# A change to a kernel

A Trainium2 kernel in raw Bass. Each change is traced through the code before it is run; then its result is given, and at the end why.

## The inputs

From the reference program:

~~~python
kernel_name = 'mk_seq_preln_d1_jaxref_r4_edf942'
_drawn_inputs = setup_inputs
def setup_inputs(seed: int=0):
    np.random.seed(seed)
    _w = jnp.asarray
    def _L0_attn_setup():
        import jax, jax.numpy as jnp
        import numpy as np
        import math
        B, S, D = (8, 512, 256)
        def _trunc_normal(key, shape, fan_in, fan_out):
            std = math.sqrt(2.0 / (fan_in + fan_out))
            return jax.random.truncated_normal(key, -3.0, 3.0, shape, jnp.float32) * std
        key = jax.random.key(seed)
        kx, kq, kk, kv, ko = jax.random.split(key, 5)
        return {'in_features': jax.random.normal(kx, (B, S, D), jnp.float32), 'Wq': _trunc_normal(kq, (D, D), D, D), 'Wk': _trunc_normal(kk, (D, D), D, D), 'Wv': _trunc_normal(kv, (D, D), D, D), 'Wo': _trunc_normal(ko, (D, D), D, D)}
    _L0_attn_in = _L0_attn_setup()
    def _L0_ffn_setup():
        import jax, jax.numpy as jnp
        import numpy as np
        E = 8
        D = 256
        H = 512
        TOP_K = 2
        key = jax.random.key(seed)
        k_x, k_g, k_w1, k_w2 = jax.random.split(key, 4)
        B, S = (4, 512)
        inp = {'input': jax.random.normal(k_x, (B, S, D), dtype=jnp.float32), 'Wg': jax.random.normal(k_g, (D, E), dtype=jnp.float32) * 0.02, 'W1': jax.random.normal(k_w1, (E, D, H), dtype=jnp.float32) * 0.02, 'b1': jnp.zeros((E, H), dtype=jnp.float32), 'W2': jax.random.normal(k_w2, (E, H, D), dtype=jnp.float32) * 0.02, 'b2': jnp.zeros((E, D), dtype=jnp.float32)}
        return inp
    _L0_ffn_in = _L0_ffn_setup()
    _d = {'L0_attn_in_features': _L0_attn_in['in_features'], 'L0_attn_Wq': _L0_attn_in['Wq'], 'L0_attn_Wk': _L0_attn_in['Wk'], 'L0_attn_Wv': _L0_attn_in['Wv'], 'L0_attn_Wo': _L0_attn_in['Wo'], 'L0_ffn_Wg': _L0_ffn_in['Wg'], 'L0_ffn_W1': _L0_ffn_in['W1'], 'L0_ffn_b1': _L0_ffn_in['b1'], 'L0_ffn_W2': _L0_ffn_in['W2'], 'L0_ffn_b2': _L0_ffn_in['b2']}
    _x0 = _d['L0_attn_in_features']
    _d['L0_attn_in_features'] = jax.random.normal(jax.random.fold_in(jax.random.key(seed), 1), (1, 4096, 256), dtype=_x0.dtype)
    del _x0
    return _d
def setup_inputs(seed=0):
    import zlib
    import numpy as np
    out = dict(_drawn_inputs(seed))
    spreads = {'L0_ffn_b1': (0.0, 0.365), 'L0_ffn_b2': (0.0, 0.1)}
    factors = {}
    for name, (base, spread) in spreads.items():
        noise = np.random.default_rng([zlib.crc32(name.encode()), seed]).standard_normal(out[name].shape)
        drawn = base * np.exp(spread * noise) if base else spread * noise
        out[name] = jnp.asarray(drawn.astype(out[name].dtype))
    for name, factor in factors.items():
        out[name] = (out[name] * factor).astype(out[name].dtype)
    return out
~~~

## The kernel

This version passes the check below. Parts that the changes do not touch are left out, as marked.

~~~python
from contextlib import ExitStack
import numpy as np
import concourse.bass as bass
from concourse import mybir
F32, F32R, I32, U32 = (mybir.dt.float32, mybir.dt.float32r, mybir.dt.int32, mybir.dt.uint32)
ALU, ACT, AX = mybir.AluOpType, mybir.ActivationFunctionType, mybir.AxisListType
P = 128
S, D, E, H = 4096, 256, 8, 512
DC, HC = D // P, H // P
QB = 512
NB = S // QB
TB = QB // P
NT = S // P
NP2 = NT // 2
SCALE = 1.0 / float(np.sqrt(D))
EPS = 1e-5
LOW = -3.0e38
REGION = S + P
ZERO_TILE = E * REGION
ROW = D + 4
C_TOK, C_E1, C_GD, C_G2 = D, D + 1, D + 2, D + 3
FT = 2 * S // P + E
FU = 4
OUT_ROWS = S + P
def chunk0(qb, j):
    return 2 * qb * (qb + 1) + j * (qb + 1)
def moe_block(nc, x, wq, wk, wv, wo, wg, w1, b1, w2, b2, out):
    xg = nc.dram_tensor("xg_rows", (ZERO_TILE + P, ROW), F32, kind="Internal").ap()
# ... lines 29 to 31 left out
    with es:
        def sb(name, shape, dt=F32, stack=es):
            return stack.enter_context(nc.sbuf_tensor(name, shape, dt))
        def sem(name):
            return es.enter_context(nc.semaphore(name))
        ident = sb("ident", [P, P])
        ones = sb("ones", [P, P])
# ... lines 39 to 41 left out
        iota_e = sb("iota_e", [P, E])
        lane = sb("lane", [P, 1])
        tok_ids = sb("tok_ids", [P, NT], I32)
        wg_sb = sb("wg_sb", [P, DC, E])
        cum = sb("cum", [P, E])
        pad_row = sb("pad_row", [P, ROW])
        tile_e = sb("tile_e", [P, FT])
        tab = sb("tab", [P, 2, FT], I32)
        ends = sb("ends", [P, 2, E])
        pad_slot = sb("pad_slot", [P, E], I32)
        tmpf = sb("tmpf", [P, 4, FT])
        iota_t = sb("iota_t", [P, FT])
        at = es.enter_context(ExitStack())
        A = lambda name, shape, dt=F32: sb(name, shape, dt, at)
        xt_hi, xt_lo = (A(n, [P, DC, S], F32R) for n in ("xt_hi", "xt_lo"))
        v_hi, v_lo = (A(n, [P, NT, D], F32R) for n in ("v_hi", "v_lo"))
        wa_hi, wa_lo, wb_hi, wb_lo = (A(n, [P, DC, D], F32R) for n in ("wa_hi", "wa_lo", "wb_hi", "wb_lo"))
# ... lines 59 to 84 left out
        mask = A("mask", [P, E])
# ... lines 86 to 91 left out
        wot = s_sb[:, 1, 4 * DC * D:5 * DC * D].rearrange("p (c n) -> p c n", c=DC)
        at.close()
        ff = es.enter_context(ExitStack())
        B = lambda name, shape, dt=F32: sb(name, shape, dt, ff)
        w1_hi, w1_lo = (B(n, [P, E, DC, H], F32R) for n in ("w1_hi", "w1_lo"))
        w2_hi, w2_lo = (B(n, [P, E, HC, D], F32R) for n in ("w2_hi", "w2_lo"))
        w_raw = B("w_raw", [P, 2, 2, DC * H])
        b1_sb = B("b1_sb", [P, E, H])
        b2_sb = B("b2_sb", [P, E, D])
        xf = B("xf", [P, FU, ROW])
        fx_hi, fx_lo = (B(n, [P, 2, DC, P], F32R) for n in ("fx_hi", "fx_lo"))
        h_sb = B("h_sb", [P, 2, H])
        ht_hi, ht_lo = (B(n, [P, 2, HC, P], F32R) for n in ("ht_hi", "ht_lo"))
        y_b = B("y_b", [P, 2, D])
        y_sb = B("y_sb", [P, 2, D])
        gate = B("gate", [P, FU])
# ... lines 108 to 110 left out
        ps = es.enter_context(nc.psum_tensor("ps", [P, 8, 512], F32))
        ps_s = ps[:, 0, :]
        ps_pt = ps[:, 1:3, 0:2 * P]
        ps_o = ps[:, 3:5, 0:D]
        ps_x, ps_v, ps_r = ps[:, 5, :], ps[:, 6, :], ps[:, 7, :]
# ... lines 116 to 123 left out
        scores_ps, scores_saved, max_ready, probs_ready = map(
            sem, ("scores_ps", "scores_saved", "max_ready", "probs_ready"))
# ... lines 126 to 131 left out
        top_chain, top_ready, hot_chain, hot_ready = map(sem, ("top_chain", "top_ready", "hot_chain", "hot_ready"))
        ex_ready, rank_ps, cum_ready, slot_chain, slots_ready = map(
            sem, ("ex_ready", "rank_ps", "cum_ready", "slot_chain", "slots_ready"))
        scattered = [sem(f"scattered{i}") for i in range(4)]
        pool_chain, x_eps, row_chain, row_ready = map(sem, ("pool_chain", "x_eps", "row_chain", "row_ready"))
        counts_ps, tab_chain, tab_ready = map(sem, ("counts_ps", "tab_chain", "tab_ready"))
        padded = sem("padded")
        fw_loaded = [sem("fw_loaded0"), sem("fw_loaded1")]
        fb_loaded, fw_hi_done, fw_done = map(sem, ("fb_loaded", "fw_hi_done", "fw_done"))
        xf_loaded = [sem(f"xf_loaded{i}") for i in range(FU)]
        fx_ps, fx_hi_done, fx_done = map(sem, ("fx_ps", "fx_hi_done", "fx_done"))
        h_ps, h_done, ht_ps, ht_hi_done, ht_done = map(sem, ("h_ps", "h_done", "ht_ps", "ht_hi_done", "ht_done"))
        y_ps, y_biased, y_done, added = map(sem, ("y_ps", "y_biased", "y_done", "added"))
        meta_chain, gate_ready = sem("meta_chain"), sem("gate_ready")
        block = es.enter_context(nc.Block())
        def over_blocks(eng, body):
            body(0)
            with eng.Fori(1, NB - 1) as qb:
                body(qb)
            body(NB - 1)
# ... lines 152 to 156 left out
        def has_next(qb):
            return not (isinstance(qb, int) and qb == NB - 1)
        def tile(qb, j):
            return qb * TB + j
        def routed(qb, j, back):
            if isinstance(qb, int):
                t = tile(qb, j) - back
                return (t if t >= 0 else None), t % TB
            return tile(qb, j) - back, (j - back) % TB
        def apart(eng):
            eng.nop(nofuse=True)
        def to3(ap, n):
            return ap.rearrange("p (c n) -> p c n", n=n)
        @block.sync
        def _(sp):
            for n, w in enumerate((wq, wk, wv, wo)):
                sp.dma_start(raw[:, n], w.rearrange("(c p) n -> p c n", p=P)).then_inc(wload, 16)
            def load_pair(nb, k):
                if not (isinstance(nb, int) and nb == 0):
                    sp.wait_ge(x_normed, 2 * nb + k - 1)
                sp.dma_start(x_in[:, k], x_tiles[:, bass.ds(2 * (2 * nb + k), 2), :]).then_inc(x_loaded[k], 16)
            def load_residual(t, j):
                if not (isinstance(t, int) and t < 2):
# ... lines 180 to 182 left out
            def store_xt(nb, k):
                sp.wait_ge(xs_done, 2 * nb + k + 1)
                at_tok = bass.ds((2 * nb + k) * 2 * P, 2 * P)
                sp.dma_start(xt_hi[:, :, at_tok].bitcast(F32), xs_hi[:].bitcast(F32)).then_inc(xt_stored[k], 16)
                sp.dma_start(xt_lo[:, :, at_tok].bitcast(F32), xs_lo[:].bitcast(F32)).then_inc(xt_stored[k], 16)
            def store_x1(t, j):
                sp.wait_ge(x1_done, t + 1)
                sp.dma_start(out_tiles[:, bass.ds(t, 1), :].rearrange("p a d -> p (a d)"), x1[:, j % 2]
                             ).then_inc(x1_stored[j % 2], 16)
            load_pair(0, 0)
            load_pair(0, 1)
            sp.dma_start(wg_sb[:], wg.rearrange("(c p) e -> p c e", p=P)).then_inc(wload, 16)
            load_residual(0, 0)
            store_xt(0, 0)
            store_xt(0, 1)
            def body(qb):
                nxt = has_next(qb)
                if nxt:
                    load_pair(qb + 1, 0)
                    load_pair(qb + 1, 1)
                for j in range(TB):
                    t1, j1 = routed(qb, j, 1)
                    if nxt and j in (1, 2):
                        store_xt(qb + 1, j - 1)
                    if t1 is not None:
                        store_x1(t1, j1)
                    if nxt or j < TB - 1:
                        load_residual(tile(qb, j) + 1, (j + 1) % TB)
            over_blocks(sp, body)
            store_x1(NT - 1, TB - 1)
            sp.wait_ge(pv_done, chunk0(NB, 0))
            sp.wait_ge(probs_ready, chunk0(NB, 0))
            sp.wait_ge(slots_ready, NT)
            for k in range(4):
                sp.wait_ge(scattered[k], 32 * (NT // 4) + (16 if k == 3 else 0))
            for k in range(2):
                sp.wait_ge(x1_stored[k], 16 * (NT // 2))
            for e in range(E):
                if e >= 2:
                    sp.wait_ge(fw_done, e - 1)
                sp.dma_start(w_raw[:, e % 2, 0].rearrange("p (c n) -> p c n", c=DC),
                             w1[e].rearrange("(c p) n -> p c n", p=P)).then_inc(fw_loaded[e % 2], 16)
                sp.dma_start(w_raw[:, e % 2, 1].rearrange("p (c n) -> p c n", c=HC),
                             w2[e].rearrange("(c p) n -> p c n", p=P)).then_inc(fw_loaded[e % 2], 16)
                if e == 1:
                    sp.dma_start(b1_sb[:], b1[None, :, :].to_broadcast([P, E, H])).then_inc(fb_loaded, 16)
                    sp.dma_start(b2_sb[:], b2[None, :, :].to_broadcast([P, E, D])).then_inc(fb_loaded, 16)
            sp.wait_ge(tab_ready, 1)
            sp.wait_ge(padded, 16 * E)
            def load_rows(t, u, first):
                if not first:
                    sp.wait_ge(fx_ps, t - FU + 1)
                    sp.wait_ge(gate_ready, t - FU + 1)
                row0 = sp.value_load(tab[0:1, 1, bass.ds(t, 1)], min_val=0, max_val=ZERO_TILE)
                sp.dma_start(xf[:, u, :], xg[bass.ds(row0, P), :]).then_inc(xf_loaded[u], 16)
            for u in range(FU):
                load_rows(u, u, True)
            with sp.Fori(1, FT // FU) as r:
                for u in range(FU):
                    load_rows(r * FU + u, u, False)
            sp.wait_ge(added, 16 * FT)
        @block.tensor
        def _(pe):
            def three(dst, pairs, start=True, stop=True, check=True):
                n = 3 * len(pairs)
                k = 0
# ... lines 249 to 272 left out
            def transpose_pair(nb, k):
                p = 2 * nb + k
                pe.wait_ge(x_normed, p + 1)
                if isinstance(nb, int) and nb == 0:
                    pe.wait_ge(wstage_sb, 3) if k == 0 else pe.wait_ge(xs_done, p)
                else:
                    pe.wait_ge(q_done, 2 * nb) if k == 0 else pe.wait_ge(xs_done, p)
                for c in range(DC):
                    for a in range(2):
# ... lines 282 to 362 left out
            def routing(qb, j):
                t2, j2 = routed(qb, j, 2)
                t3, _ = routed(qb, j, 3)
                t4, _ = routed(qb, j, 4)
                t5, _ = routed(qb, j, 5)
                if t3 is not None and (not isinstance(t3, int) or t3 < NT):
                    pe.wait_ge(x2t_sb, t3 + 1)
                if t4 is not None:
                    pe.wait_ge(top_ready, t4 + 1)
                if t5 is not None:
                    pe.wait_ge(slots_ready, t5 + 1)
                if t4 is not None:
                    rank(t4)
                if t3 is not None and (not isinstance(t3, int) or t3 < NT):
                    logits(t3)
                if t2 is not None and (not isinstance(t2, int) or t2 < NT):
                    transpose_x2(t2, j2)
# ... lines 380 to 421 left out
                        queries_first(qb + 1)
                    if nxt and j == 3:
                        queries_rest(qb + 1)
            over_blocks(pe, body)
            for j in range(4):
                routing(NB, j)
            pe.wait_ge(cum_ready, NT)
            pe.wait_ge(slots_ready, NT)
            nc.tensor.matmul(ps_r[:, 0:E], ones[:], cum[:], start=True, stop=True).then_inc(counts_ps, 1)
            pe.wait_ge(tab_ready, 1)
            def transpose_rows(t, u, early):
                pe.wait_ge(xf_loaded[u], 16 * (t // FU + 1) if isinstance(t, int) else 16 * early)
                if not (isinstance(t, int) and t < 2):
                    pe.wait_ge(fx_done, t - 1)
                for c in range(DC):
                    ins = nc.tensor.transpose(ps[:, 2 + u % 2, c * P:(c + 1) * P], xf[:, u, c * P:(c + 1) * P], ident[:])
                ins.then_inc(fx_ps, 1)
            def up(t, u, e):
                pe.wait_ge(fx_done, t + 1)
                if not (isinstance(t, int) and t < 2):
                    pe.wait_ge(h_done, t - 1)
                w = lambda m, c: m[:, bass.ds(e, 1), c, :].rearrange("p a n -> p (a n)")
                three(ps[:, u % 2, :], [((fx_hi[:, u % 2, c], fx_lo[:, u % 2, c]), (w(w1_hi, c), w(w1_lo, c)))
                                        for c in range(DC)]).then_inc(h_ps, 1)
            def down(t, u, e):
                pe.wait_ge(ht_done, t + 1)
                if not (isinstance(t, int) and t < 2):
                    pe.wait_ge(y_biased, t - 1)
                w = lambda m, c: m[:, bass.ds(e, 1), c, :].rearrange("p a n -> p (a n)")
                three(ps[:, 6 + u % 2, 0:D], [((ht_hi[:, u % 2, c], ht_lo[:, u % 2, c]), (w(w2_hi, c), w(w2_lo, c)))
                                              for c in range(HC)]).then_inc(y_ps, 1)
            def transpose_h(t, u):
                pe.wait_ge(h_done, t + 1)
                if not (isinstance(t, int) and t < 2):
                    pe.wait_ge(ht_done, t - 1)
                for c in range(HC):
                    ins = nc.tensor.transpose(ps[:, 4 + u % 2, c * P:(c + 1) * P], h_sb[:, u % 2, c * P:(c + 1) * P], ident[:])
                ins.then_inc(ht_ps, 1)
            transpose_rows(0, 0, 1)
            pe.wait_ge(fw_done, E)
            def turn(t, u, r):
                e = pe.value_load(tab[0:1, 0, bass.ds(t, 1)], min_val=0, max_val=E - 1)
                up(t, u, e)
                if not (isinstance(t, int) and t == FT - 1):
                    transpose_rows(t + 1, (u + 1) % FU, r + 1 if u < FU - 1 else r + 2)
                if not (isinstance(t, int) and t == 0):
                    e_last = pe.value_load(tab[0:1, 0, bass.ds(t - 1, 1)], min_val=0, max_val=E - 1)
                    down(t - 1, (u - 1) % FU, e_last)
                transpose_h(t, u)
            for u in range(FU):
                turn(u, u, 0)
            with pe.Fori(1, FT // FU - 1) as r:
                for u in range(FU):
                    turn(r * FU + u, u, r)
            for u in range(FU):
                turn(FT - FU + u, u, FT // FU - 1)
            e = pe.value_load(tab[0:1, 0, FT - 1:FT], min_val=0, max_val=E - 1)
            down(FT - 1, FU - 1, e)
        @block.scalar
        def _(act):
            copy = nc.scalar.copy
            act.wait_ge(wstage_ps, 1)
            copy(wa_hi[:].rearrange("p c n -> p (c n)"), ps_x[:]).then_inc(wstage_hi, 1)
            act.wait_ge(wstage_ps, 2)
            copy(wot.rearrange("p c n -> p (c n)"), ps_v[:]).then_inc(wstage_sb, 1)
            act.wait_ge(wstage_ps, 3)
            copy(wb_hi[:].rearrange("p c n -> p (c n)"), ps_x[:]).then_inc(wstage_hi, 1)
            def xs_high(nb, k):
                p = 2 * nb + k
# ... lines 491 to 494 left out
                elif not (isinstance(nb, int) and nb == 0):
                    act.wait_ge(v_ps, p)
                    act.wait_ge(xt_stored[1], 32 * nb)
                copy(xs_hi[:].rearrange("p c n -> p (c n)"), ps_x[:]).then_inc(xs_hi_done, 1)
            def v_high(nb, k):
                p = 2 * nb + k
                act.wait_ge(v_ps, p + 1)
                copy(v_hi[:, bass.ds(2 * p, 2), :], to3(ps_v, D)).then_inc(v_hi_done, 1)
            def q_high_first(nb):
                act.wait_ge(q_ps, 2 * nb + 1)
                copy(q_hi[:, :, 0:P], to3(ps_x[:, 0:DC * P], P)).then_inc(q_hi_done, 1)
            def q_high_rest(nb):
                act.wait_ge(q_ps, 2 * nb + 2)
                copy(q_hi[:, 0, P:QB], ps_x[:, 0:QB - P])
                copy(q_hi[:, 1, P:QB], ps_v[:, 0:QB - P]).then_inc(q_hi_done, 1)
            def exps(n, j, src, width, col):
                if not (isinstance(n, int) and n == 0):
                    act.wait_ge(pt_ps, 2 * n)
                apart(act)
                nc.scalar.activation(probs[:, 0:width], src, ACT.Exp, bias=neg_max[:, j % 2:j % 2 + 1],
                                     scale=SCALE, accum_out=sums[:, j % 2, col]).then_inc(probs_ready, 1)
            def pt_high(n, blocks):
                if not (isinstance(n, int) and n == 0):
                    act.wait_ge(pv_done, n)
                act.wait_ge(pt_ps, 2 * n + (1 if blocks > 2 else 2))
                w = min(blocks, 2)
                copy(pt_hi[:, 0:w], to3(ps_pt[:, 0, 0:w * P], P)).then_inc(pt_hi_done, 1 if blocks > 2 else 2)
                if blocks > 2:
                    act.wait_ge(pt_ps, 2 * n + 2)
                    w = blocks - 2
                    copy(pt_hi[:, 2:2 + w], to3(ps_pt[:, 1, 0:w * P], P)).then_inc(pt_hi_done, 1)
            def routing(qb, j):
                t2, _ = routed(qb, j, 2)
                if t2 is not None and (not isinstance(t2, int) or t2 < NT):
                    act.wait_ge(x2t_ps, t2 + 1)
                    if not (isinstance(t2, int) and t2 == 0):
                        act.wait_ge(logits_ps, t2)
                    copy(x2t[:].rearrange("p c n -> p (c n)"), ps_r[:, 0:D]).then_inc(x2t_sb, 1)
            def gate_exp(qb, j):
                t3, j3 = routed(qb, j, 3)
                if t3 is not None and (not isinstance(t3, int) or t3 < NT):
                    act.wait_ge(top_ready, t3 + 1)
                    k = j3 % 2
                    if not (isinstance(t3, int) and t3 < 2):
                        act.wait_ge(row_ready, t3 - 1)
                    nc.scalar.activation(ex[:, k:k + 1], top[:, k, 0:1], ACT.Exp, bias=top[:, k, 1:2],
                                         scale=-1.0).then_inc(ex_ready, 1)
# ... lines 542 to 575 left out
                    if nxt and j == 2:
                        q_high_first(qb + 1)
                    if nxt and j == 3:
                        q_high_rest(qb + 1)
                    gate_exp(qb, j)
            over_blocks(act, body)
            for j in range(3):
                routing(NB, j)
                gate_exp(NB, j)
            for e in range(E):
                act.wait_ge(fw_loaded[e % 2], 32 * (e // 2 + 1))
                copy(w1_hi[:, e].rearrange("p c n -> p (c n)"), w_raw[:, e % 2, 0])
                copy(w2_hi[:, e].rearrange("p c n -> p (c n)"), w_raw[:, e % 2, 1]).then_inc(fw_hi_done, 1)
            def fx_high(t, u):
                act.wait_ge(fx_ps, t + 1)
                if not (isinstance(t, int) and t < 2):
                    act.wait_ge(h_ps, t - 1)
                copy(fx_hi[:, u % 2].rearrange("p c n -> p (c n)"), ps[:, 2 + u % 2, 0:D]).then_inc(fx_hi_done, 1)
            def ht_high(t, u):
                act.wait_ge(ht_ps, t + 1)
# ... lines 596 to 605 left out
            fx_high(0, 0)
            def turn(t, u):
                if not (isinstance(t, int) and t == FT - 1):
                    fx_high(t + 1, (u + 1) % FU)
                ht_high(t, u)
                if not (isinstance(t, int) and t == 0):
                    y_gated(t - 1, (u - 1) % FU)
# ... lines 613 to 621 left out
        def _(dve):
            V = nc.vector
            def low(dst, src, high):
                return V.tensor_tensor(dst, src, high.bitcast(F32), ALU.subtract)
# ... lines 626 to 696 left out
            def attention_out(t, j, n_end, half):
                k = j % 2
                dve.wait_ge(probs_ready, n_end)
                V.tensor_reduce(lsum[:, 0:1], sums[:, k, :], AX.X, ALU.add).then_inc(x1_chain, 1)
                dve.wait_ge(x1_chain, 4 * t + 1)
                V.reciprocal(lsum[:, 1:2], lsum[:, 0:1]).then_inc(x1_chain, 1)
                dve.wait_ge(x1_chain, 4 * t + 2)
                dve.wait_ge(res_loaded[k], 16 * half)
                if not (isinstance(t, int) and t < 2):
                    dve.wait_ge(x1_stored[k], 16 * (half - 1))
                dve.wait_ge(pv_done, n_end)
                V.scalar_tensor_tensor(x1[:, k], ps_o[:, k], lsum[:, 1:2], x_res[:, k], ALU.mult, ALU.add
                                       ).then_inc(x1_done, 1)
                dve.wait_ge(x1_done, t + 1)
                V.bn_stats(stat2[:], x1[:, k]).then_inc(x1_chain, 1)
                dve.wait_ge(x1_chain, 4 * t + 3)
                apart(dve)
                V.bn_aggr(mv2[:, k], stat2[:]).then_inc(x1_chain, 1)
                dve.wait_ge(x1_chain, 4 * t + 4)
                V.tensor_scalar(rstd2[:, k, 0:1], mv2[:, k, 1:2], EPS, None, ALU.add).then_inc(x1_stats, 1)
            def x2_normalise(t, j, turn4):
                k = j % 2
                dve.wait_ge(rstd2_ready, t + 1)
                if not (isinstance(t, int) and t < 4):
                    dve.wait_ge(scattered[j], 32 * turn4 + (16 if j == 3 else 0))
                V.tensor_scalar(rows[:, j, 0:D], x1[:, k], mv2[:, k, 0:1], rstd2[:, k, 1:2], ALU.subtract, ALU.mult
                                ).then_inc(x2_ready, 1)
# ... lines 724 to 745 left out
            def routing(qb, j):
                t2, _ = routed(qb, j, 2)
                t3, j3 = routed(qb, j, 3)
                t4, j4 = routed(qb, j, 4)
                live = lambda t: t is not None and (not isinstance(t, int) or t < NT)
                if live(t2) and live(t3):
                    dve.wait_ge(x2t_sb, t2 + 1)
                if live(t3):
                    choose(t3, j3)
                if t4 is not None:
                    slots(t4, j4)
# ... lines 757 to 824 left out
            body(1)
            with dve.Fori(2, NB - 1) as qb:
                body(qb)
            body(NB - 1)
            attention_out(NT - 1, TB - 1, chunk0(NB, 0), NT // 2)
            x2_normalise(NT - 1, TB - 1, NB - 1)
            for j in range(4):
                routing(NB, j)
            link_n = [0]
            def link(ins):
                link_n[0] += 1
                ins.then_inc(tab_chain, 1)
                dve.wait_ge(tab_chain, link_n[0])
            dve.wait_ge(counts_ps, 1)
            link(V.tensor_scalar(tmpf[:, 0, 0:E], ps_r[:, 0:E], lane[:, 0:1], None, ALU.add))
            V.tensor_copy(pad_slot[:], tmpf[:, 0, 0:E]).then_inc(tab_ready, 1)
            link(V.scalar_tensor_tensor(tmpf[:, 1, 0:E], iota_e[:], -float(REGION), ps_r[:, 0:E], ALU.mult, ALU.add))
            link(V.tensor_scalar(tmpf[:, 2, 0:E], tmpf[:, 1, 0:E], 1.0 / P, (P - 1.0) / P - 127.5 / 256, ALU.mult, ALU.add))
            link(V.tensor_copy(tab[:, 0, 0:E], tmpf[:, 2, 0:E]))
            link(V.tensor_copy(ends[:, 0], tab[:, 0, 0:E]))
            link(V.tensor_tensor_scan(ends[:, 1], ones[:, 0:E], ends[:, 0], 0.0, ALU.mult, ALU.add))
            link(V.memset(tmpf[:, 0:2, :], 0.0))
            for e in range(E):
                V.tensor_scalar(tmpf[:, 2, :], iota_t[:], ends[:, 1, e:e + 1], None, ALU.is_ge)
                link(V.scalar_tensor_tensor(tmpf[:, 0, :], iota_t[:], ends[:, 1, e:e + 1], tmpf[:, 0, :], ALU.is_ge, ALU.add))
                link(V.scalar_tensor_tensor(tmpf[:, 1, :], tmpf[:, 2, :], ends[:, 0, e:e + 1], tmpf[:, 1, :], ALU.mult, ALU.add))
            link(V.tensor_tensor(tmpf[:, 2, :], iota_t[:], tmpf[:, 1, :], ALU.subtract))
            link(V.tensor_scalar(tmpf[:, 2, :], tmpf[:, 2, :], float(P), None, ALU.mult))
            link(V.scalar_tensor_tensor(tmpf[:, 2, :], tmpf[:, 0, :], float(REGION), tmpf[:, 2, :], ALU.mult, ALU.add))
            link(V.tensor_scalar(tmpf[:, 2, :], tmpf[:, 2, :], float(ZERO_TILE), None, ALU.min))
            link(V.tensor_scalar(tile_e[:], tmpf[:, 0, :], E - 1.0, None, ALU.min))
            link(V.tensor_copy(tab[:, 1, :], tmpf[:, 2, :]))
            link(V.tensor_copy(tab[:, 0, :], tile_e[:]))
            V.tensor_copy(tmpf[:, 3, 0:1], tile_e[:, 0:1]).then_inc(tab_ready, 1)
            for e in range(E):
                dve.wait_ge(fw_hi_done, e + 1)
                V.tensor_tensor(w1_lo[:, e].rearrange("p c n -> p (c n)"), w_raw[:, e % 2, 0],
                                w1_hi[:, e].rearrange("p c n -> p (c n)").bitcast(F32), ALU.subtract)
                V.tensor_tensor(w2_lo[:, e].rearrange("p c n -> p (c n)"), w_raw[:, e % 2, 1],
                                w2_hi[:, e].rearrange("p c n -> p (c n)").bitcast(F32), ALU.subtract).then_inc(fw_done, 1)
            dve.wait_ge(fb_loaded, 32)
            def add_b1(t, u, e):
                dve.wait_ge(h_ps, t + 1)
                if not (isinstance(t, int) and t < 2):
                    dve.wait_ge(ht_ps, t - 1)
                V.tensor_tensor(h_sb[:, u % 2], ps[:, u % 2, :],
                                b1_sb[:, bass.ds(e, 1), :].rearrange("p a n -> p (a n)"), ALU.add).then_inc(h_done, 1)
            def fx_low(t, u):
                dve.wait_ge(fx_hi_done, t + 1)
                low(fx_lo[:, u % 2].rearrange("p c n -> p (c n)"), ps[:, 2 + u % 2, 0:D],
                    fx_hi[:, u % 2].rearrange("p c n -> p (c n)")).then_inc(fx_done, 1)
            def ht_low(t, u):
                dve.wait_ge(ht_hi_done, t + 1)
                V.scalar_tensor_tensor(ht_lo[:, u % 2].rearrange("p c n -> p (c n)"), ps[:, 4 + u % 2, :], 0.0,
                                       ht_hi[:, u % 2].rearrange("p c n -> p (c n)").bitcast(F32), ALU.max,
                                       ALU.subtract).then_inc(ht_done, 1)
            def add_b2(t, u, e):
                dve.wait_ge(y_ps, t + 1)
                if not (isinstance(t, int) and t < 2):
                    dve.wait_ge(y_done, t - 1)
                V.tensor_tensor(y_b[:, u % 2], ps[:, 6 + u % 2, 0:D],
                                b2_sb[:, bass.ds(e, 1), :].rearrange("p a n -> p (a n)"), ALU.add).then_inc(y_biased, 1)
            def expert(t):
                return dve.value_load(tab[0:1, 0, bass.ds(t, 1)], min_val=0, max_val=E - 1)
            fx_low(0, 0)
            def turn(t, u):
                add_b1(t, u, expert(t))
                if not (isinstance(t, int) and t == FT - 1):
                    fx_low(t + 1, (u + 1) % FU)
                if not (isinstance(t, int) and t == 0):
                    add_b2(t - 1, (u - 1) % FU, expert(t - 1))
                ht_low(t, u)
            for u in range(FU):
                turn(u, u)
            with dve.Fori(1, FT // FU - 1) as r:
                for u in range(FU):
                    turn(r * FU + u, u)
            for u in range(FU):
                turn(FT - FU + u, u)
            add_b2(FT - 1, FU - 1, expert(FT - 1))
        @block.gpsimd
        def _(pool):
            G = nc.gpsimd
            n = [0]
            def link(ins):
                n[0] += 1
                ins.then_inc(pool_chain, 1)
                pool.wait_ge(pool_chain, n[0])
# ... lines 913 to 916 left out
            G.memset(sums[:], 0.0).then_inc(pool_chain, 1)
            G.memset(pad_row[:], 0.0).then_inc(pool_chain, 1)
            G.memset(cum[:], 0.0).then_inc(pool_chain, 1)
            G.memset(ones[:], 1.0).then_inc(pool_chain, 1)
            n[0] = 8
            pool.wait_ge(pool_chain, 8)
# ... lines 923 to 934 left out
            G.tensor_copy(slot_f[:, 0], half_neg[:]).then_inc(consts_ready, 1)
            pool.dma_start(xg[ZERO_TILE:ZERO_TILE + P, :], pad_row[:]).then_inc(scattered[3], 16)
            def x_rsqrt(nb, k):
                p = 2 * nb + k
# ... lines 939 to 941 left out
                apart(pool)
                G.tensor_scalar(rstd[:, :, 0:1], mv[:, :, 1:2], EPS, None, ALU.add).then_inc(x_eps, 1)
                pool.wait_ge(x_eps, p + 1)
                G.tensor_tensor(rstd[:, :, 1:2], rstd[:, :, 0:1], half_neg[:].rearrange("p (a b) -> p a b", b=1), ALU.pow
# ... lines 946 to 954 left out
            def one_hots(t, j):
                k = j % 2
                pool.wait_ge(top_ready, t + 1)
                if not (isinstance(t, int) and t == 0):
                    add_choices(t - 1)
                if not (isinstance(t, int) and t < 2):
                    pool.wait_ge(slots_ready, t - 1)
                apart(pool)
                G.tensor_copy(top_f[:, k], top_i[:, k, 0:2]).then_inc(hot_chain, 1)
                pool.wait_ge(hot_chain, 3 * t + 1)
                apart(pool)
                G.tensor_copy(rows[:, j, C_E1:C_E1 + 1], top_f[:, k, 0:1])
                for c in range(2):
                    G.tensor_scalar(hot[:, k, c], iota_e[:], top_f[:, k, c:c + 1], None, ALU.is_equal
                                    ).then_inc(hot_chain, 1)
                pool.wait_ge(hot_chain, 3 * t + 3)
                G.tensor_tensor(mask[:], hot[:, k, 0], hot[:, k, 1], ALU.add).then_inc(hot_ready, 1)
            def add_choices(t):
                pool.wait_ge(rank_ps, t + 1)
                pool.wait_ge(hot_ready, t + 1)
                G.tensor_tensor(cum[:], cum[:], mask[:], ALU.add).then_inc(cum_ready, 1)
                pool.wait_ge(cum_ready, t + 1)
            def scatter(t, j):
                k = j % 2
                pool.wait_ge(slots_ready, t + 1)
                apart(pool)
                G.tensor_tensor(rows[:, j, C_G2:C_G2 + 1], ex[:, k:k + 1], den[:, 1 + k:2 + k], ALU.mult
                                ).then_inc(row_chain, 1)
                G.tensor_copy(slot_i[:, j], slot_f[:, k])
                G.tensor_copy(rows[:, j, C_TOK:C_TOK + 1].bitcast(I32), tok_ids[:, bass.ds(t, 1)])
                pool.wait_ge(row_chain, t + 1)
                apart(pool)
                G.tensor_scalar(rows[:, j, C_GD:C_GD + 1], rows[:, j, C_G2:C_G2 + 1], -2.0, 1.0, ALU.mult, ALU.add
                                ).then_inc(row_ready, 1)
                pool.wait_ge(row_ready, t + 1)
                apart(pool)
                for c in range(2):
                    G.indirect_dma_start(out=xg, out_offset=bass.IndirectOffsetOnAxis(ap=slot_i[:, j, c:c + 1].bitcast(U32), axis=0),
                                         in_=rows[:, j, :], in_offset=None).then_inc(scattered[j], 16)
            def body(qb):
                nxt = has_next(qb)
                for j in range(TB):
                    if nxt and j < 2:
                        x_rsqrt(qb + 1, j)
                    t1, j1 = routed(qb, j, 1)
                    t3, j3 = routed(qb, j, 3)
                    t4, j4 = routed(qb, j, 4)
                    if t3 is not None:
                        one_hots(t3, j3)
                    if t1 is not None:
                        x1_rsqrt(t1, j1)
                    if t4 is not None:
                        scatter(t4, j4)
            over_blocks(pool, body)
            x1_rsqrt(NT - 1, TB - 1)
            for j in range(4):
                t3, j3 = routed(NB, j, 3)
                t4, j4 = routed(NB, j, 4)
                if t3 < NT:
                    one_hots(t3, j3)
                else:
                    add_choices(NT - 1)
                scatter(t4, j4)
            pool.wait_ge(tab_ready, 1)
            for e in range(E):
                G.indirect_dma_start(out=xg, out_offset=bass.IndirectOffsetOnAxis(ap=pad_slot[:, e:e + 1].bitcast(U32), axis=0),
                                     in_=pad_row[:], in_offset=None).then_inc(padded, 16)
            for k in range(2):
                pool.wait_ge(x1_stored[k], 16 * (NT // 2))
            pool.wait_ge(tab_ready, 2)
            def read_columns(t, u, r):
                pool.wait_ge(xf_loaded[u], 16 * (r + 1))
                if not (isinstance(t, int) and t < FU):
                    pool.wait_ge(y_done, t - FU + 1)
                apart(pool)
                G.tensor_copy(dest[:, u:u + 1], xf[:, u, C_TOK:C_TOK + 1].bitcast(I32))
                G.tensor_copy(e_now[:, u:u + 1], tile_e[:, bass.ds(t, 1)]).then_inc(meta_chain, 1)
                pool.wait_ge(meta_chain, 3 * t + 1)
                apart(pool)
                G.tensor_scalar(gsel[:, u:u + 1], xf[:, u, C_E1:C_E1 + 1], e_now[:, u:u + 1], None, ALU.is_equal
                                ).then_inc(meta_chain, 1)
                pool.wait_ge(meta_chain, 3 * t + 2)
                G.tensor_tensor(gsel[:, u:u + 1], gsel[:, u:u + 1], xf[:, u, C_GD:C_GD + 1], ALU.mult).then_inc(meta_chain, 1)
                pool.wait_ge(meta_chain, 3 * t + 3)
                G.tensor_tensor(gate[:, u:u + 1], gsel[:, u:u + 1], xf[:, u, C_G2:C_G2 + 1], ALU.add).then_inc(gate_ready, 1)
            def add_rows(t, u):
                pool.wait_ge(y_done, t + 1)
# ... lines 1042 to 1045 left out
                G.indirect_dma_start(out=out, out_offset=bass.IndirectOffsetOnAxis(ap=dest[:, u:u + 1].bitcast(U32), axis=0),
                                     in_=y_sb[:, u % 2], in_offset=None, compute_op=ALU.add).then_inc(added, 16)
            def turn(t, u, r):
                read_columns(t, u, r)
                if not (isinstance(t, int) and t == 0):
                    add_rows(t - 1, (u - 1) % FU)
# ... lines 1052 to 1056 left out
            add_rows(FT - 1, FU - 1)
            pool.wait_ge(added, 16 * FT)
_INS = ["L0_attn_in_features", "L0_attn_Wq", "L0_attn_Wk", "L0_attn_Wv", "L0_attn_Wo", "L0_ffn_Wg", "L0_ffn_W1",
        "L0_ffn_b1", "L0_ffn_W2", "L0_ffn_b2"]
def kernel(**inputs):
# ... lines 1062 to 1067 left out
    for name in _INS:
        a = _np.ascontiguousarray(inputs[name])
        arrays[f"in_{name}"] = a
        args.append(nc.dram_tensor(f"in_{name}", a.shape, _mybir.dt.from_np(a.dtype), kind="ExternalInput").ap())
    args.append(nc.dram_tensor("out_0", (OUT_ROWS, D), _mybir.dt.float32, kind="ExternalOutput").ap())
# ... lines 1073 to 1076 left out
~~~

## The check

Each version is built for the chip and then run in the instruction-level simulator with its race detector on. The run must end, and the outputs must be finite and agree with the reference within bounds. A version can fail by a data race, a semaphore race, a deadlock, NaN or inf, wrong values, a read of memory that it has not written, or a refusal by the build. The simulator fills memory that was never written with NaN and refuses most reads of bytes that still belong to an earlier tile.

## Change 1, to the kernel above

~~~diff
--- before.py
+++ after.py
@@ -47,9 +47,10 @@
         pad_row = sb("pad_row", [P, ROW])
         tile_e = sb("tile_e", [P, FT])
         tab = sb("tab", [P, 2, FT], I32)
-        ends = sb("ends", [P, 2, E])
+        cnt = sb("cnt", [P, 4, E])
+        cnt_i = sb("cnt_i", [P, E], I32)
         pad_slot = sb("pad_slot", [P, E], I32)
-        tmpf = sb("tmpf", [P, 4, FT])
+        tmpf = sb("tmpf", [P, 2, FT])
         iota_t = sb("iota_t", [P, FT])
         at = es.enter_context(ExitStack())
         A = lambda name, shape, dt=F32: sb(name, shape, dt, at)
@@ -95,9 +96,9 @@
         B = lambda name, shape, dt=F32: sb(name, shape, dt, ff)
         w1_hi, w1_lo = (B(n, [P, E, DC, H], F32R) for n in ("w1_hi", "w1_lo"))
         w2_hi, w2_lo = (B(n, [P, E, HC, D], F32R) for n in ("w2_hi", "w2_lo"))
-        w_raw = B("w_raw", [P, 2, 2, DC * H])
         b1_sb = B("b1_sb", [P, E, H])
         b2_sb = B("b2_sb", [P, E, D])
+        past = B("past", [P, FT, E])
         xf = B("xf", [P, FU, ROW])
         fx_hi, fx_lo = (B(n, [P, 2, DC, P], F32R) for n in ("fx_hi", "fx_lo"))
         h_sb = B("h_sb", [P, 2, H])
@@ -135,9 +136,11 @@
         scattered = [sem(f"scattered{i}") for i in range(4)]
         pool_chain, x_eps, row_chain, row_ready = map(sem, ("pool_chain", "x_eps", "row_chain", "row_ready"))
         counts_ps, tab_chain, tab_ready = map(sem, ("counts_ps", "tab_chain", "tab_ready"))
-        padded = sem("padded")
-        fw_loaded = [sem("fw_loaded0"), sem("fw_loaded1")]
-        fb_loaded, fw_hi_done, fw_done = map(sem, ("fb_loaded", "fw_hi_done", "fw_done"))
+        pads_ready, padded = sem("pads_ready"), sem("padded")
+        w1_loaded = [sem(f"w1_loaded{e}") for e in range(E)]
+        w2_loaded = [sem(f"w2_loaded{e}") for e in range(E)]
+        fb_loaded, w1_hi_done, w2_hi_done, w1_done, w2_done = map(
+            sem, ("fb_loaded", "w1_hi_done", "w2_hi_done", "w1_done", "w2_done"))
         xf_loaded = [sem(f"xf_loaded{i}") for i in range(FU)]
         fx_ps, fx_hi_done, fx_done = map(sem, ("fx_ps", "fx_hi_done", "fx_done"))
         h_ps, h_done, ht_ps, ht_hi_done, ht_done = map(sem, ("h_ps", "h_done", "ht_ps", "ht_hi_done", "ht_done"))
@@ -189,6 +192,14 @@
                 sp.wait_ge(x1_done, t + 1)
                 sp.dma_start(out_tiles[:, bass.ds(t, 1), :].rearrange("p a d -> p (a d)"), x1[:, j % 2]
                              ).then_inc(x1_stored[j % 2], 16)
+            def load_ffn_first():
+                sp.wait_ge(scores_saved, chunk0(NB, 0))
+                for e in range(E):
+                    sp.dma_start(w1_lo[:, e].bitcast(F32), w1[e].rearrange("(c p) n -> p c n", p=P)
+                                 ).then_inc(w1_loaded[e], 16)
+                sp.dma_start(b1_sb[:], b1[None, :, :].to_broadcast([P, E, H])).then_inc(fb_loaded, 16)
+                sp.wait_ge(probs_ready, chunk0(NB - 1, TB - 1))
+                sp.dma_start(b2_sb[:], b2[None, :, :].to_broadcast([P, E, D])).then_inc(fb_loaded, 16)
             load_pair(0, 0)
             load_pair(0, 1)
             sp.dma_start(wg_sb[:], wg.rearrange("(c p) e -> p c e", p=P)).then_inc(wload, 16)
@@ -204,6 +215,8 @@
                     t1, j1 = routed(qb, j, 1)
                     if nxt and j in (1, 2):
                         store_xt(qb + 1, j - 1)
+                    if not nxt and j == TB - 1:
+                        load_ffn_first()
                     if t1 is not None:
                         store_x1(t1, j1)
                     if nxt or j < TB - 1:
@@ -211,23 +224,18 @@
             over_blocks(sp, body)
             store_x1(NT - 1, TB - 1)
             sp.wait_ge(pv_done, chunk0(NB, 0))
-            sp.wait_ge(probs_ready, chunk0(NB, 0))
-            sp.wait_ge(slots_ready, NT)
+            for e in range(E):
+                sp.dma_start(w2_lo[:, e].bitcast(F32), w2[e].rearrange("(c p) n -> p c n", p=P)
+                             ).then_inc(w2_loaded[e], 16)
+            sp.wait_ge(pads_ready, 1)
+            for e in range(E):
+                row0 = sp.value_load(pad_slot[0:1, e:e + 1], min_val=0, max_val=ZERO_TILE)
+                sp.dma_start(xg[bass.ds(row0, P), :], pad_row[:]).then_inc(padded, 16)
+            sp.wait_ge(tab_ready, 1)
             for k in range(4):
                 sp.wait_ge(scattered[k], 32 * (NT // 4) + (16 if k == 3 else 0))
             for k in range(2):
                 sp.wait_ge(x1_stored[k], 16 * (NT // 2))
-            for e in range(E):
-                if e >= 2:
-                    sp.wait_ge(fw_done, e - 1)
-                sp.dma_start(w_raw[:, e % 2, 0].rearrange("p (c n) -> p c n", c=DC),
-                             w1[e].rearrange("(c p) n -> p c n", p=P)).then_inc(fw_loaded[e % 2], 16)
-                sp.dma_start(w_raw[:, e % 2, 1].rearrange("p (c n) -> p c n", c=HC),
-                             w2[e].rearrange("(c p) n -> p c n", p=P)).then_inc(fw_loaded[e % 2], 16)
-                if e == 1:
-                    sp.dma_start(b1_sb[:], b1[None, :, :].to_broadcast([P, E, H])).then_inc(fb_loaded, 16)
-                    sp.dma_start(b2_sb[:], b2[None, :, :].to_broadcast([P, E, D])).then_inc(fb_loaded, 16)
-            sp.wait_ge(tab_ready, 1)
             sp.wait_ge(padded, 16 * E)
             def load_rows(t, u, first):
                 if not first:
@@ -425,9 +433,8 @@
             over_blocks(pe, body)
             for j in range(4):
                 routing(NB, j)
-            pe.wait_ge(cum_ready, NT)
-            pe.wait_ge(slots_ready, NT)
-            nc.tensor.matmul(ps_r[:, 0:E], ones[:], cum[:], start=True, stop=True).then_inc(counts_ps, 1)
+            nc.tensor.matmul(ps_r[:, 0:E], ones[:], mask[:], start=True, stop=False)
+            nc.tensor.matmul(ps_r[:, 0:E], ones[:], cum[:], start=False, stop=True).then_inc(counts_ps, 1)
             pe.wait_ge(tab_ready, 1)
             def transpose_rows(t, u, early):
                 pe.wait_ge(xf_loaded[u], 16 * (t // FU + 1) if isinstance(t, int) else 16 * early)
@@ -458,24 +465,30 @@
                     ins = nc.tensor.transpose(ps[:, 4 + u % 2, c * P:(c + 1) * P], h_sb[:, u % 2, c * P:(c + 1) * P], ident[:])
                 ins.then_inc(ht_ps, 1)
             transpose_rows(0, 0, 1)
-            pe.wait_ge(fw_done, E)
-            def turn(t, u, r):
-                e = pe.value_load(tab[0:1, 0, bass.ds(t, 1)], min_val=0, max_val=E - 1)
+            pe.wait_ge(w1_done, E)
+            def expert(t):
+                return pe.value_load(tab[0:1, 0, bass.ds(t, 1)], min_val=0, max_val=E - 1)
+            def turn(t, u, r, e_last):
+                e = expert(t)
                 up(t, u, e)
                 if not (isinstance(t, int) and t == FT - 1):
                     transpose_rows(t + 1, (u + 1) % FU, r + 1 if u < FU - 1 else r + 2)
                 if not (isinstance(t, int) and t == 0):
-                    e_last = pe.value_load(tab[0:1, 0, bass.ds(t - 1, 1)], min_val=0, max_val=E - 1)
+                    if isinstance(t, int) and t == 1:
+                        pe.wait_ge(w2_done, E)
                     down(t - 1, (u - 1) % FU, e_last)
                 transpose_h(t, u)
+                return e
+            e = None
             for u in range(FU):
-                turn(u, u, 0)
+                e = turn(u, u, 0, e)
             with pe.Fori(1, FT // FU - 1) as r:
+                e = expert(r * FU - 1)
                 for u in range(FU):
-                    turn(r * FU + u, u, r)
+                    e = turn(r * FU + u, u, r, e)
+            e = expert(FT - FU - 1)
             for u in range(FU):
-                turn(FT - FU + u, u, FT // FU - 1)
-            e = pe.value_load(tab[0:1, 0, FT - 1:FT], min_val=0, max_val=E - 1)
+                e = turn(FT - FU + u, u, FT // FU - 1, e)
             down(FT - 1, FU - 1, e)
         @block.scalar
         def _(act):
@@ -579,13 +592,18 @@
                         q_high_rest(qb + 1)
                     gate_exp(qb, j)
             over_blocks(act, body)
-            for j in range(3):
+            def weights_high(hi, raw_at, loaded, done, e):
+                act.wait_ge(loaded[e], 16)
+                copy(hi[:, e].rearrange("p c n -> p (c n)"), raw_at[:, e].bitcast(F32).rearrange("p c n -> p (c n)")
+                     ).then_inc(done, 1)
+            for j in range(4):
                 routing(NB, j)
-                gate_exp(NB, j)
+                if j < 3:
+                    gate_exp(NB, j)
+                for e in (2 * j, 2 * j + 1):
+                    weights_high(w1_hi, w1_lo, w1_loaded, w1_hi_done, e)
             for e in range(E):
-                act.wait_ge(fw_loaded[e % 2], 32 * (e // 2 + 1))
-                copy(w1_hi[:, e].rearrange("p c n -> p (c n)"), w_raw[:, e % 2, 0])
-                copy(w2_hi[:, e].rearrange("p c n -> p (c n)"), w_raw[:, e % 2, 1]).then_inc(fw_hi_done, 1)
+                weights_high(w2_hi, w2_lo, w2_loaded, w2_hi_done, e)
             def fx_high(t, u):
                 act.wait_ge(fx_ps, t + 1)
                 if not (isinstance(t, int) and t < 2):
@@ -828,40 +846,42 @@
             body(NB - 1)
             attention_out(NT - 1, TB - 1, chunk0(NB, 0), NT // 2)
             x2_normalise(NT - 1, TB - 1, NB - 1)
+            def weights_low(lo, hi, hi_done, done, e):
+                dve.wait_ge(hi_done, e + 1)
+                flat = lambda m: m[:, e].rearrange("p c n -> p (c n)")
+                V.tensor_tensor(flat(lo), flat(lo).bitcast(F32), flat(hi).bitcast(F32), ALU.subtract).then_inc(done, 1)
             for j in range(4):
                 routing(NB, j)
+                if j < 3:
+                    for e in (2 * j, 2 * j + 1):
+                        weights_low(w1_lo, w1_hi, w1_hi_done, w1_done, e)
             link_n = [0]
             def link(ins):
                 link_n[0] += 1
                 ins.then_inc(tab_chain, 1)
                 dve.wait_ge(tab_chain, link_n[0])
             dve.wait_ge(counts_ps, 1)
-            link(V.tensor_scalar(tmpf[:, 0, 0:E], ps_r[:, 0:E], lane[:, 0:1], None, ALU.add))
-            V.tensor_copy(pad_slot[:], tmpf[:, 0, 0:E]).then_inc(tab_ready, 1)
-            link(V.scalar_tensor_tensor(tmpf[:, 1, 0:E], iota_e[:], -float(REGION), ps_r[:, 0:E], ALU.mult, ALU.add))
-            link(V.tensor_scalar(tmpf[:, 2, 0:E], tmpf[:, 1, 0:E], 1.0 / P, (P - 1.0) / P - 127.5 / 256, ALU.mult, ALU.add))
-            link(V.tensor_copy(tab[:, 0, 0:E], tmpf[:, 2, 0:E]))
-            link(V.tensor_copy(ends[:, 0], tab[:, 0, 0:E]))
-            link(V.tensor_tensor_scan(ends[:, 1], ones[:, 0:E], ends[:, 0], 0.0, ALU.mult, ALU.add))
-            link(V.memset(tmpf[:, 0:2, :], 0.0))
+            V.tensor_copy(pad_slot[:], ps_r[:, 0:E]).then_inc(pads_ready, 1)
+            link(V.scalar_tensor_tensor(cnt[:, 0], iota_e[:], -float(REGION), ps_r[:, 0:E], ALU.mult, ALU.add))
+            link(V.tensor_scalar(cnt[:, 1], cnt[:, 0], 1.0 / P, (P - 1.0) / P - 127.5 / 256, ALU.mult, ALU.add))
+            link(V.tensor_copy(cnt_i[:], cnt[:, 1]))
+            link(V.tensor_copy(cnt[:, 2], cnt_i[:]))
+            link(V.tensor_tensor_scan(cnt[:, 3], ones[:, 0:E], cnt[:, 2], 0.0, ALU.mult, ALU.add))
+            over_t = lambda ap: ap[:, None, :].to_broadcast([P, FT, E])
+            link(V.tensor_tensor(past[:], iota_t[:, :, None].to_broadcast([P, FT, E]), over_t(cnt[:, 3]), ALU.is_ge))
+            V.tensor_reduce(tmpf[:, 0, :], past[:], AX.X, ALU.add)
+            link(V.tensor_scalar(cnt[:, 1], cnt[:, 2], -float(P), float(REGION), ALU.mult, ALU.add))
+            link(V.tensor_tensor(past[:], past[:], over_t(cnt[:, 1]), ALU.mult))
+            link(V.tensor_reduce(tmpf[:, 1, :], past[:], AX.X, ALU.add))
+            link(V.scalar_tensor_tensor(tmpf[:, 1, :], iota_t[:], float(P), tmpf[:, 1, :], ALU.mult, ALU.add))
+            V.tensor_scalar(tile_e[:], tmpf[:, 0, :], E - 1.0, None, ALU.min)
+            link(V.tensor_scalar(tmpf[:, 1, :], tmpf[:, 1, :], float(ZERO_TILE), None, ALU.min))
+            V.tensor_copy(tab[:, 1, :], tmpf[:, 1, :])
+            V.tensor_copy(tab[:, 0, :], tile_e[:]).then_inc(tab_ready, 1)
+            for e in (E - 2, E - 1):
+                weights_low(w1_lo, w1_hi, w1_hi_done, w1_done, e)
             for e in range(E):
-                V.tensor_scalar(tmpf[:, 2, :], iota_t[:], ends[:, 1, e:e + 1], None, ALU.is_ge)
-                link(V.scalar_tensor_tensor(tmpf[:, 0, :], iota_t[:], ends[:, 1, e:e + 1], tmpf[:, 0, :], ALU.is_ge, ALU.add))
-                link(V.scalar_tensor_tensor(tmpf[:, 1, :], tmpf[:, 2, :], ends[:, 0, e:e + 1], tmpf[:, 1, :], ALU.mult, ALU.add))
-            link(V.tensor_tensor(tmpf[:, 2, :], iota_t[:], tmpf[:, 1, :], ALU.subtract))
-            link(V.tensor_scalar(tmpf[:, 2, :], tmpf[:, 2, :], float(P), None, ALU.mult))
-            link(V.scalar_tensor_tensor(tmpf[:, 2, :], tmpf[:, 0, :], float(REGION), tmpf[:, 2, :], ALU.mult, ALU.add))
-            link(V.tensor_scalar(tmpf[:, 2, :], tmpf[:, 2, :], float(ZERO_TILE), None, ALU.min))
-            link(V.tensor_scalar(tile_e[:], tmpf[:, 0, :], E - 1.0, None, ALU.min))
-            link(V.tensor_copy(tab[:, 1, :], tmpf[:, 2, :]))
-            link(V.tensor_copy(tab[:, 0, :], tile_e[:]))
-            V.tensor_copy(tmpf[:, 3, 0:1], tile_e[:, 0:1]).then_inc(tab_ready, 1)
-            for e in range(E):
-                dve.wait_ge(fw_hi_done, e + 1)
-                V.tensor_tensor(w1_lo[:, e].rearrange("p c n -> p (c n)"), w_raw[:, e % 2, 0],
-                                w1_hi[:, e].rearrange("p c n -> p (c n)").bitcast(F32), ALU.subtract)
-                V.tensor_tensor(w2_lo[:, e].rearrange("p c n -> p (c n)"), w_raw[:, e % 2, 1],
-                                w2_hi[:, e].rearrange("p c n -> p (c n)").bitcast(F32), ALU.subtract).then_inc(fw_done, 1)
+                weights_low(w2_lo, w2_hi, w2_hi_done, w2_done, e)
             dve.wait_ge(fb_loaded, 32)
             def add_b1(t, u, e):
                 dve.wait_ge(h_ps, t + 1)
@@ -887,21 +907,26 @@
             def expert(t):
                 return dve.value_load(tab[0:1, 0, bass.ds(t, 1)], min_val=0, max_val=E - 1)
             fx_low(0, 0)
-            def turn(t, u):
-                add_b1(t, u, expert(t))
+            def turn(t, u, e_last):
+                e = expert(t)
+                add_b1(t, u, e)
                 if not (isinstance(t, int) and t == FT - 1):
                     fx_low(t + 1, (u + 1) % FU)
                 if not (isinstance(t, int) and t == 0):
-                    add_b2(t - 1, (u - 1) % FU, expert(t - 1))
+                    add_b2(t - 1, (u - 1) % FU, e_last)
                 ht_low(t, u)
+                return e
+            e = None
             for u in range(FU):
-                turn(u, u)
+                e = turn(u, u, e)
             with dve.Fori(1, FT // FU - 1) as r:
+                e = expert(r * FU - 1)
                 for u in range(FU):
-                    turn(r * FU + u, u)
+                    e = turn(r * FU + u, u, e)
+            e = expert(FT - FU - 1)
             for u in range(FU):
-                turn(FT - FU + u, u)
-            add_b2(FT - 1, FU - 1, expert(FT - 1))
+                e = turn(FT - FU + u, u, e)
+            add_b2(FT - 1, FU - 1, e)
         @block.gpsimd
         def _(pool):
             G = nc.gpsimd
@@ -1015,13 +1040,9 @@
                 else:
                     add_choices(NT - 1)
                 scatter(t4, j4)
-            pool.wait_ge(tab_ready, 1)
-            for e in range(E):
-                G.indirect_dma_start(out=xg, out_offset=bass.IndirectOffsetOnAxis(ap=pad_slot[:, e:e + 1].bitcast(U32), axis=0),
-                                     in_=pad_row[:], in_offset=None).then_inc(padded, 16)
             for k in range(2):
                 pool.wait_ge(x1_stored[k], 16 * (NT // 2))
-            pool.wait_ge(tab_ready, 2)
+            pool.wait_ge(tab_ready, 1)
             def read_columns(t, u, r):
                 pool.wait_ge(xf_loaded[u], 16 * (r + 1))
                 if not (isinstance(t, int) and t < FU):
~~~

### Trace

1. The diff in order, without judgement.
- SBUF: `ends` goes; `cnt` [P,4,E] and `cnt_i` arrive; `tmpf` shrinks to two rows; `w_raw` goes; `past` [P,FT,E] arrives.
- Semaphores: `pads_ready`, per-expert `w1_loaded` and `w2_loaded`, and split `w1_hi_done`, `w2_hi_done`, `w1_done`, `w2_done`.
- Sync: `load_ffn_first` loads w1 into `w1_lo`, then b1 and b2, in the last block. w2 loads follow `pv_done`. Pad rows are written by eight plain DMAs at `row0`.
- Tensor: the waits `cum_ready, NT` and `slots_ready, NT` go. The count becomes `ones` times `mask` plus `ones` times `cum`. Expert numbers are carried between turns.
- Scalar and Vector: weight splitting is interleaved with the routing tail; the table is computed through `past`.
- GpSimd: the indirect pads go; one `tab_ready, 1` wait remains.

2. Space and placement. `w_raw` took 2*2*1024*4 = 16384 bytes per partition. `past` takes 72*8*4 = 2304, so the second stack shrinks. `xt_hi` and `xt_lo` are 2*4096*4 = 32768 bytes each, as are `v_hi` and `v_lo` (32*256*4). `w1_hi`, `w1_lo`, `w2_hi` and `w2_lo` are also 32768 each. If both stacks begin at the same address, w1 lies over xt and w2 over v. Space closes.

3. Is xt free when `w1_lo` is loaded? The load waits for `scores_saved` at chunk0(8,0) = 2*8*9 = 144, all score chunks. `w1_hi` is written only after `w1_loaded[e]` reaches 16, hence later still. The w2 loads follow `pv_done` 144, when v has been consumed. b1, b2 and `past` lie over buffers declared in omitted lines 59 to 91, so their neighbours cannot be settled here.

4. Can the early load deadlock? It runs at qb = 7, j = 3, before `store_x1(30)`. Tile 31 needs `x1_stored` only for tile 29, stored at j = 2, and its residual was requested at j = 2. Tile 30 needs tile 28, already stored. `probs_ready` at chunk0(7,3) = 112+24 = 136 also precedes tile 31. Nothing that the early load waits for depends on the delayed store.

5. Can the weight splitting deadlock? Scalar at tail j = 0 does routing(30), gate_exp(29), then experts 0 and 1. Vector at j = 0 runs `choose(29)` before waiting for `w1_hi_done` 1 and 2. At j = 2, `choose(31)` precedes its weights, and gate_exp(31) waits on it. Vector postpones experts 6 and 7 until after the table, while Scalar produces them at j = 3. No printed cycle appears.

6. Table arithmetic. With end_e the running tile count, `past` is 1 where t >= end_e. Its sum is the expert. The row is 128*t plus the sum of past*(4224 - 128*n_e). For t = 0 it is 0; for the first tile of expert 1 it is 128*n_0 + 4224 - 128*n_0 = 4224. Past the last end the value is clipped to `ZERO_TILE`. `tensor_reduce` and the new `tensor_scalar` are neighbours without a wait, but one writes `tmpf` and the other `cnt[:, 1]`; `past` is rewritten only after the link on the later one. The first instruction of the pair is not itself linked, but it precedes the linked one in Vector's strict FIFO, so the waited increment on the later one covers it before the overwrite of `past`.

7. Pads. A pad block covers row0 to row0+127, past every scattered row of that expert; 4096+128 = 4224 stays in the region. `pad_slot` is written before `pads_ready`, and partition 0 is read after it. These bytes are disjoint from scatters still in flight if the count is right. The load wait `padded, 16 * E` equals 128 from eight DMAs.

8. The count matmuls. Which value of `cum` is intended? Adding `ones` times `mask` to `ones` times `cum` counts the last tile separately, so `cum` must be the value before `add_choices(31)`. At tail j = 3, Tensor has NB*4+3 = 35: t4 = 31, t5 = 30. It waits `top_ready` 32 and `slots_ready` 31, then issues `rank(31)`. t3 = 32 and t2 = 33 are out of range, so the new matmuls follow immediately.

9. What does GpSimd do then? At its tail j = 3, t3 = 32, so `if t3 < NT` is false and `add_choices(NT - 1)` runs. That branch is unchanged context. It waits `rank_ps` >= 32 and `hot_ready` >= 32, then executes `G.tensor_tensor(cum[:], cum[:], mask[:], ALU.add)`. `rank_ps` counts one rank per tile, as the `t + 1` waits show, so 32 arrives with `rank(31)`, before the new matmuls on the in-order Tensor queue.

10. Does anything order that write with the new read of `cum`? GpSimd never waits on `counts_ps`. Tensor no longer waits on `cum_ready` 32; `slots_ready` 31 concerns tile 30. The body of `rank` is omitted, but `rank(31)` cannot wait for `cum_ready` 32, since that increment itself waits for `rank(31)`. The Tensor read and the GpSimd write of the same SBUF bytes are therefore unordered in both directions. A late read would also count tile 31 twice.

11. The other removed wait. `slots(31)` on Vector follows `rank(31)` and ends in `slots_ready` 32. The new matmul writes `ps_r`, bank 7, without that wait. The lines of `rank` and `slots` are omitted, so their bank is not visible. If slots reads its rank from `ps_r`, Tensor writes the bank as Vector reads it; the Trainium skill's PSUM page calls two engines in one bank and quadrant a collision, even at different columns. This would be a second fault of the same kind.

12. Remaining places. Carried expert registers match: the loop reloads `r * FU - 1` at each trip, first 3, and the tail reloads 67 before turn 68. Tensor waits `w1_done` 8 before the first `up` and `w2_done` 8 before `down(0)`. Both totals are reached.

13. Weighing. The unordered `cum` access exists on every schedule, needs no hidden line, and comes before the table can be built. Wrong values could follow from it, but the race detector would meet the access pair first. A data race is forecast.

Verdict before the run: it fails with a data race (chance of passing: 5 in 100).

### Result

The version failed with a data race.

~~~text
RaceCondition: Single-core race (core 0)
WRITE(cum) without proper synchronization with prior op READ(cum) which is PE instruction #3630, but this WRITE is only synchronized with PE instructions through #3628.
Prior Instruction I-2130 :  PE Matmult out=[dt.float32@ps_set+3584:[[4096, 128], [1, 8]]] in=[dt.float32@cum_set:[[8, 128], [1, 8]], dt.float32@ones_set:[[128, 128], [1, 128]]] start_tensor_calc=False stop_tensor_calc=True tile_size=(128, 128) tile_position=(0, 0)  update:S[counts_ps]++1
Current Instruction I-6453 :  PL TensorTensor wait:S[hot_ready]>=32 out=[dt.float32@cum_set:[[8, 128], [1, 8]]] in=[dt.float32@cum_set:[[8, 128], [1, 8]], dt.float32@mask_set:[[8, 128], [1, 8]]] op=AluOpType.add  update:S[cum_ready]++1
~~~

## Trying a fix

Step 10 found this fault: PE #3630 is the `cum` count matmul, and `hot_ready` 32 marks GpSimd's `add_choices(NT - 1)`; #3628 likely ends `rank(31)`. That update is now superfluous. Step 11's likely hazard on `ps_r` needs the removed `slots_ready, NT` wait back.

~~~diff
--- before.py
+++ after.py
@@ -434,4 +434,5 @@
             for j in range(4):
                 routing(NB, j)
+            pe.wait_ge(slots_ready, NT)
             nc.tensor.matmul(ps_r[:, 0:E], ones[:], mask[:], start=True, stop=False)
             nc.tensor.matmul(ps_r[:, 0:E], ones[:], cum[:], start=False, stop=True).then_inc(counts_ps, 1)
@@ -1038,6 +1039,4 @@
                 if t3 < NT:
                     one_hots(t3, j3)
-                else:
-                    add_choices(NT - 1)
                 scatter(t4, j4)
             for k in range(2):
~~~

With no update for tile 31, `cum` holds tiles 0 to 30 and the `mask` matmul adds tile 31 once; `cum_ready` ends at 31, which no printed wait exceeds. Vector reaches `slots(31)` before it waits for `counts_ps`, so the restored wait closes no printed cycle. Hidden overlaps of `past`, `b1_sb` or `b2_sb` with older buffers, and pads beside scatters in flight, remain the risk. Chance of passing: 77 in 100.

The patched version passed the check.

The run confirms that no reported race on `cum` is left and that the outputs agree; the patched version was not run on a chip. Dropping tile 31's update cures the fault. The restored `slots_ready, NT` wait rests on a guess at the left-out `rank` and `slots`, was not tested alone, and gives up the count's possible overlap with `slots(31)`.

## Why change 1 failed

A buffer that one engine reads and another updates needs an order between the two, whichever value is wanted. In the kernel before the change, `pe.wait_ge(cum_ready, NT)` placed the read after the last update. Once `mask` supplies the last tile, the count must be taken without that update. A chip is exposed too: a read after the add counts tile 31 twice, which misplaces pads and can spoil the table; how often that would happen was not run.

The trace in hindsight. The forecast was right. Steps 8 to 10 decided it, and they hold.

Step 3 is false in one detail: under step 2's assumption that both stacks begin at the same address, `b1_sb` follows `w2_lo`, so its first 8192 of 16384 bytes lie over `wa_hi`, `wa_lo`, `wb_hi` and `wb_lo`, which are printed, and only the rest lies over buffers in the omitted lines.

The pass of the patched version supports the conclusions of steps 2 to 7 and 12 for the simulator only, including the placement of `past` and the biases that step 3 left open.

Step 11 rested on the omitted `rank` and `slots`. The message places the matmul's output at ps_set+3584 = 7*512, bank 7, but no run shows a conflict there. The patched version still writes `ps_r`, now after `slots_ready` 32. Since both hunks ran together, the pass does not tell whether that wait was needed. Step 9 inferred the `rank_ps` count from its waits, since `rank` is left out.

To carry over. When a matmul starts adding the last tile's `mask` itself and drops its wait on the accumulator, check that the other engine's final accumulate is also gone or is ordered after the read. Look in the unchanged tail loop, and count that tile's contributions.
